# A change to a kernel

A Trainium2 kernel in raw Bass. Each change is traced through the code before it is run; then its result is given, and at the end why.

## The inputs

The reference program's inputs, by name, type and shape:

~~~text
x: float32 [3125, 64]
src: int32 [100000]
dst: int32 [100000]
edge_attr_128: float32 [100000, 128]
edge_attr_64: float32 [100000, 64]
edge_type_32: int32 [100000]
L0_gnn_relation_weight: float32 [32, 64, 64]
L0_gnn_res_w1: float32 [64, 64]
L0_gnn_res_w2: float32 [64, 64]
L2_gnn_W_f: float32 [256, 64]
L2_gnn_b_f: float32 [64]
L2_gnn_W_s: float32 [256, 64]
L2_gnn_b_s: float32 [64]
L3_gnn_W1l: float32 [64, 320]
L3_gnn_b1l: float32 [320]
L3_gnn_W1r: float32 [64, 320]
L3_gnn_b1r: float32 [320]
L3_gnn_att1: float32 [5, 64]
L3_gnn_bias1: float32 [64]
L3_gnn_W2l: float32 [64, 320]
L3_gnn_b2l: float32 [320]
L3_gnn_W2r: float32 [64, 320]
L3_gnn_b2r: float32 [320]
L3_gnn_att2: float32 [5, 64]
L3_gnn_bias2: float32 [64]
L3_gnn_Wfc: float32 [64, 64]
L3_gnn_bfc: float32 [64]
~~~

## The kernel

This version passes the check below. Parts that the changes do not touch are left out, as marked.

~~~python
from contextlib import ExitStack, contextmanager
import concourse.bass as bass
from concourse import mybir
P = 128
N, D = 3125, 64
E = 100000
R = 32
H = 5
HD = H * D
DE = 128
NB = N // 125
NR = P * NB
# ... lines 13 to 17 left out
K = 28
NCH = J // K
CE = 128
CS = 2 * CE
CH = EP // CS
# ... lines 23 to 33 left out
NC = EP // CW
# ... lines 35 to 42 left out
WR = 42
ZC = D + 2
ZH = H * ZC
TR = ZH + D
KC = 12
# ... lines 48 to 51 left out
CR, CQ = 112, J // 112
PN, BP = 4, 8
NP = 1568
assert NP >= J + N // PN + 1 and NP % (BP * NCH) == 0 and NP % CR == 0 and PN * R == P
# ... lines 56 to 63 left out
class Chain:
    def __init__(self, eng, sem):
        self.eng, self.sem, self.n, self.turn = eng, sem, 0, None
# ... lines 67 to 72 left out
    def wait(self, at=None):
        self.eng.wait_ge(self.sem, self.count() if at is None else at)
    def link(self, ins):
        self.mark(ins)
        self.wait()
    def begin(self, i, each):
        self.before, self.each, self.turn = self.n, each, i * each
    def end(self, turns):
        assert self.n - self.before == self.each, (self.n - self.before, self.each)
        self.n = self.before + self.each * turns
        self.turn = None
class Space:
# ... lines 85 to 94 left out
    def pool_sem(self, g, n):
        self.sems.append(g.pool_sems[n])
        return g.pool_sems[n]
# ... lines 98 to 112 left out
def setup(nc, g, a):
# ... lines 114 to 124 left out
    with phase(nc) as s:
# ... lines 126 to 137 left out
        rows = s.sem("rows")
        zeroed, zeros = s.sem("zeroed"), s.sem("zeros_stored")
        zerof = s.sb("zerof", [P, D])
        with nc.Block() as block:
# ... lines 142 to 166 left out
            def _(v):
# ... lines 168 to 186 left out
                v.wait_ge(rows, 1)
# ... lines 188 to 196 left out
            @block.tensor
            def _(pe):
                pe.wait_ge(made, 3)
                pe.wait_ge(split, 1)
                pe.matmul(psR[:, 0, 0:P], ones[:, :], diag[:, 0, :], start=True, stop=True)
                pe.matmul(psR[:, 1, 0:P], ones[:, :], diag[:, 1, :], start=True, stop=True).then_inc(rows, 1)
def gather_columns(pool, table, width, index, stage, buf, c, i, k, done, staged):
    c.link(pool.tensor_copy(stage[:, k, :], index[:, bass.ds((i * 2 + k) * K, K)]))
    pool.sem_inc(staged, 1)
    for j in range(K):
        pool.indirect_dma_start(buf[:, k, j, 0:width] if width == buf.shape[3] else buf[:, k, j, D:2 * D], None,
                                table, bass.IndirectOffsetOnAxis(stage[:, k, j:j + 1], 0)).then_inc(done[k], 16)
def first_tables(nc, g, a):
    g.hpST, g.same = g.pairs.sb("hpST", [P, J], i32), g.pairs.sb("same", [P, NP])
    g.pair_rel, g.pair_base = g.pairs.sb("pair_rel", [1, NP], i32), g.pairs.sb("pair_base", [1, NP // BP], i32)
    g.last_pair = g.pairs.sb("last_pair", [1, J], i32)
    g.colsT, g.iotaB = g.hot.sb("colsT", [P, 2, 2, S], bf16), g.hot.sb("iotaB", [P, P], bf16)
    PT = NP // CR
    with phase(nc) as t:
        w = t.sb("relw", [P, R * D])
        xT = t.sb("xT", [P, 2, P])
        stage = t.sb("stage", [P, 2, R, 2 * D])
# ... lines 219 to 236 left out
        first_i, first = t.sb("first_i", [CH // 7, 7], i32), t.sb("first", [CH // 7, 7])
        ones, iotaI = t.sb("ones", [P, P]), t.sb("iotaI", [P, P], i32)
        diag = t.sb("diag", [CH // 7, 7, CH // 7])
        win, begin = t.sb("win", [P, CH]), t.sb("begin", [P, CH])
# ... lines 241 to 243 left out
        before = t.sb("before", [P, max(SQ, PT) + 1, J], bf16)
# ... lines 245 to 252 left out
        got_rows, got_keys = t.pool_sem(g, 0), t.pool_sem(g, 1)
        chunks_of = lambda ap: ap.rearrange("(p q e) -> p q e", p=CR, e=CE)
        with nc.Block() as block:
# ... lines 256 to 285 left out
            def _(pool):
# ... lines 287 to 298 left out
                for q in range(SQ):
                    for n, name in enumerate(("src", "dst")):
                        pool.indirect_dma_start(raw[:, n, q, :], None, a[name].rearrange("(c e) -> c e", e=CS),
                                                bass.IndirectOffsetOnAxis(chG_i[:, q:q + 1], 0)).then_inc(got_rows, 16)
                pool.wait_ge(keys_out, 16)
                pool.wait_ge(chosen, 1)
                for t in range(PT):
                    pool.indirect_dma_start(keys[:, t, :], None, g.key_rows,
                                            bass.IndirectOffsetOnAxis(column_i[:, t:t + 1], 0)).then_inc(got_keys, 16)
# ... lines 308 to 312 left out
            def _(pe):
                for b in range(NB):
# ... lines 315 to 319 left out
                    for h in range(2):
                        if b >= 1:
                            pe.wait_ge(half_out[h], b)
                        for q in range(2):
                            end = pe.matmul(psH[:, h, q * 512:(q + 1) * 512], xT[:, b % 2, :],
                                            w[:, (2 * h + q) * 512:(2 * h + q + 1) * 512], start=True, stop=True)
                        end.then_inc(half_made[h], 1)
                    if b == 1:
                        pe.wait_ge(wide, 1)
                        for q in range(7):
                            at = (q % 4) * (CH // 7)
                            end = pe.matmul(psX[:, q // 4, at:at + CH // 7], ones[0:CH // 7, :], diag[:, q, :],
                                            start=True, stop=True)
                        end.then_inc(spread, 1)
                pe.wait_ge(hidden, 1)
                pe.wait_ge(cols, 1)
                for q in range(CQ):
                    end = pe.transpose(psX[:, q // 4, (q % 4) * CR:(q % 4 + 1) * CR], hps[:, q, :], g.ident[0:CR, 0:CR])
                end.then_inc(turned, 1)
# ... lines 339 to 349 left out
            def _(act):
# ... lines 351 to 355 left out
                def put_x(b):
                    if b >= 2:
                        act.wait_ge(hpx_out[b % 2], 16 * (b // 2))
                    act.activation(stage[:, b % 2, :, D:2 * D], g.x[:, b, :].unsqueeze(1).to_broadcast([P, R, D]),
# ... lines 360 to 362 left out
                for b in range(NB):
                    for h in range(2):
                        act.wait_ge(half_made[h], b + 1)
                        act.activation(stage[:, b % 2, h * (R // 2):(h + 1) * (R // 2), 0:D],
# ... lines 367 to 372 left out
                    act.dma_start(g.hpx[0:NR * R, :].rearrange("(p b r) c -> p b (r c)", b=NB, r=R)[:, b, :],
                                  stage[:, b % 2].rearrange("p r c -> p (r c)")).then_inc(hpx_out[b % 2], 16)
# ... lines 375 to 379 left out
            def _(v):
# ... lines 381 to 387 left out
                c.mark(v.tensor_copy(begin[:, :], chunk_i[:, :, :].rearrange("p q c -> p (q c)")))
                c.mark(v.tensor_copy(col[:, :], col_i[:, :]))
                c.mark(v.tensor_copy(pair[:, :], pair_i[:, :]))
                c.link(v.tensor_copy(first[:, :], first_i[:, :]))
                c.link(v.tensor_scalar(first[:, :], first[:, :], 1.0 / WD, -0.4, ALU.mult, ALU.add))
                c.link(v.tensor_scalar(first[:, :], first[:, :], WHOLE, -WHOLE, ALU.add, ALU.add))
                c.link(v.tensor_tensor(diag[:, :, :], first[:, :].unsqueeze(2).to_broadcast([CH // 7, 7, CH // 7]),
# ... lines 395 to 409 left out
                c.link(v.tensor_tensor(begin[:, :], begin[:, :], win[:, :], ALU.add))
                def chunks(out, bounds, at, rows, n):
                    c.link(v.tensor_tensor(before[0:rows, 0:n, 0:CH], bounds[0:rows, :].unsqueeze(1).to_broadcast([rows, n, CH]),
                                           at[:, :].unsqueeze(2).to_broadcast([rows, n, CH]), ALU.is_le))
                    c.link(v.tensor_reduce(out[:, :], before[0:rows, 0:n, 0:CH], X, ALU.add))
                    c.link(v.tensor_scalar(out[:, :], out[:, :], -1.0, None, ALU.add))
                chunks(chG, begin, stepG, SP, SQ)
# ... lines 417 to 429 left out
                chunks(chR, begin, stepR, SP, SQ + 1)
# ... lines 431 to 459 left out
                for q in range(CQ):
                    c.mark(v.tensor_copy(g.hpST[:, q:J:CQ], psX[:, q // 4, (q % 4) * CR:(q % 4 + 1) * CR]))
# ... lines 462 to 491 left out
        at = bass.ds(tile * TS + lo, n) if not isinstance(tile, int) else slice(tile * TS + lo, tile * TS + lo + n)
# ... lines 493 to 542 left out
        sp.wait_ge(self.moved, tile * self.NG + (self.NG + self.RING))
        at = bass.ds(tile * P, P) if not isinstance(tile, int) else slice(tile * P, (tile + 1) * P)
        sp.dma_start(self.g.adj[at, :], self.tile[:, r].rearrange("p a c -> p (a c)")).then_inc(self.stored[r], 16)
    def sp_end(self, sp, turns):
        for r in range(self.tiles):
            sp.wait_ge(self.stored[r], (turns + 1) * 16)
def relation_rows(nc, g, a):
    M = NP // BP // NCH
    PC, W = M * BP, BP * CE
    LAST = NCH // 2 - 1
    TB = 3
    UNIT_AT = {0: (0, 1), 3: (1, 0), 5: (1, 1), 7: (2, 0), 10: (2, 1), 12: (3, 0)}
    parts_at = [[divmod(q, Tiles.NG) for q in range(TB * Tiles.NG * n // (2 * M), TB * Tiles.NG * (n + 1) // (2 * M))]
                for n in range(2 * M)]
    assert M * BP * NCH == NP and TB * (NCH // 2) == NT and TB * Tiles.NG % Tiles.RING == 0
    with phase(nc) as s:
        stage, rows = s.sb("stage_i", [P, 2, K], i32), s.sb("rows_s", [P, 2, K, 2 * D])
        locs, near = s.sb("pair_loc", [P, 2, PC * CE], u8), s.sb("near", [P, 2, W], bf16)
        hot, window = s.sb("pair_hot", [P, 2, W]), s.sb("window", [P, 2, BP, D])
        run, same = s.sb("pair_run", [P, 2, PC, D]), s.sb("same_c", [P, 2, PC])
        lane_i, lane = s.sb("lane_i", [P, 1], i32), s.sb("lane", [P, 1])
        psP = s.ps("psP", [P, 2, BP * D])
        got = [s.pool_sem(g, k) for k in range(2)]
        two = lambda name: [s.sem(f"{name}{k}") for k in range(2)]
        locs_in, window_in, run_out, t_out, x_out = (two(n) for n in ("locs_in", "window_in", "run_out", "t_out", "x_out"))
        dve_c, copied, staged, numbered, laned, told = (
            s.sem(n) for n in ("dve_c", "copied", "staged", "numbered", "laned", "told"))
        paired, neared, hot_ready, chained = (s.sem(n) for n in ("paired", "neared", "hot_ready", "chained"))
        tiles = Tiles(nc, g, s, TB)
        batch = lambda i, n: i * (2 * M) + n
        blocks = g.hpx[0:NR * R, :].rearrange("(n r) c -> r n c", r=PN * R)
        with nc.Block() as block:
            @block.sync
            def _(sp):
# ... lines 577 to 584 left out
                def turn(i, first, last):
                    for k in range(2):
                        x = i * 2 + k
                        base = nc.values_load_multi_w_load_instructions(
                            g.pair_base[0:1, bass.ds(x * M, M)], engines=[mybir.EngineType.SP], min_val=0, max_val=NR // PN - BP,
                            skip_runtime_bounds_check_because="bounded where the table is made")[1]
                        for m in range(M):
                            n = k * M + m
                            sp.wait_ge(paired, batch(i, n) + 1)
                            sp.dma_start(window[:, n % 2], blocks[:, bass.ds(base[m], BP), 0:D]).then_inc(window_in[n % 2], 16)
                            if m == 2:
                                if not (last and k == 1):
                                    sp.wait_ge(hot_ready, x * M + 1)
                                    load_locs(x + 1, 1 - k)
                            if n == 2 and not first:
                                tiles.store(sp, i - 1, 2)
                            if n == 7:
                                tiles.store(sp, i, 0)
                            if n == 12:
                                tiles.store(sp, i, 1)
                            if m == 4 and not (first and k == 0):
                                store_runs(x - 1, 1 - k)
                load_locs(0, 0)
                turn(0, True, False)
                with sp.Fori(1, LAST) as i:
                    turn(i, False, False)
                turn(LAST, False, True)
                store_runs(NCH - 1, 1)
                tiles.store(sp, LAST, 2)
                tiles.sp_end(sp, NCH // 2)
                for k in range(2):
                    sp.wait_ge(run_out[k], (NCH // 2 + 1) * 16)
            @block.gpsimd
            def _(pool):
                c = Chain(pool, copied)
                pool.iota(lane_i[:, :], pattern=[[1, 1]], base=-1, channel_multiplier=-1).then_inc(numbered, 1)
                with pool.Fori(0, NCH // 2) as i:
                    c.begin(i, 2)
                    for k in range(2):
                        pool.wait_ge(t_out[k], i * 16 + 16)
                        pool.wait_ge(x_out[k], i * 16 + 16)
                        gather_columns(pool, g.hpx, 2 * D, g.hpST, stage, rows, c, i, k, got, staged)
                c.end(NCH // 2)
            @block.tensor
            def _(pe):
                tiles.pe_begin(pe)
                pe.sem_inc(paired, 2)
                with pe.Fori(0, NCH // 2) as i:
                    for n in range(2 * M):
                        k, m = divmod(n, M)
                        rel = nc.values_load_multi_w_load_instructions(
                            g.pair_rel[0:1, bass.ds(batch(i, n) * BP, BP)], engines=[mybir.EngineType.PE], min_val=0, max_val=BP - 1,
                            skip_runtime_bounds_check_because="bounded where the table is made")[1]
# ... lines 638 to 648 left out
            def _(act):
# ... lines 650 to 654 left out
                def pair_hots(i, n):
                    k, m = divmod(n, M)
# ... lines 657 to 662 left out
                def turn(i, last):
                    for n in range(2 * M):
                        k, m = divmod(n, M)
                        if n + 1 < 2 * M:
                            pair_hots(i, n + 1)
                        elif not last:
                            pair_hots(i + 1, 0)
                        for r, part in parts_at[n]:
                            tiles.move(act, i, r, part)
                        if m == M - 1:
                            x = i * 2 + k
                            act.wait_ge(got[k], i * (16 * K) + 16 * K)
                            act.dma_start(g.t_rows.rearrange("p (j c) -> p j c", c=D)[:, bass.ds(x * K, K), :],
                                          rows[:, k, :, 0:D]).then_inc(t_out[k], 16)
                            act.dma_start(g.x_src.rearrange("(j p) c -> p j c", p=P)[:, bass.ds(x * K, K), :],
                                          rows[:, k, :, D:2 * D]).then_inc(x_out[k], 16)
                pair_hots(0, 0)
                with act.Fori(0, LAST) as i:
                    turn(i, False)
                turn(LAST, True)
                for k in range(2):
                    act.wait_ge(t_out[k], (NCH // 2 + 1) * 16)
                    act.wait_ge(x_out[k], (NCH // 2 + 1) * 16)
            @block.vector
            def _(v):
# ... lines 688 to 695 left out
                def runs(i, n):
                    k, m = divmod(n, M)
# ... lines 698 to 708 left out
                def turn(i, last):
                    for n in range(2 * M):
                        runs(i, n)
                        if n in UNIT_AT and not (last and UNIT_AT[n][0] == TB):
                            r, half = UNIT_AT[n]
                            tiles.one_hots(c, v, i * TB + r, half)
                before = c.n
                with v.Fori(0, LAST) as i:
                    c.begin(i, len(UNIT_AT))
# ... lines 718 to 721 left out
                c.end(LAST)
                turn(LAST, True)
def relation_scores(nc, g):
    B, HK = 4, K // 2
    TURNS = NCH // B
    with phase(nc) as s:
        dst_z, ef, t = (s.sb(n, [P, B, K, D]) for n in ("dst_z", "ef", "t_z"))
        sc, sj, rows = s.sb("sc", [P, B, K]), s.sb("sj", [P, J]), s.sb("score_r", [CR, CQ, CE])
# ... lines 730 to 738 left out
        made, dve, degrees, total, before, sq, sqd = (
            s.sem(n) for n in ("made", "dve", "degrees", "total", "before", "sq", "sqd"))
# ... lines 741 to 751 left out
        with nc.Block() as block:
            @block.sync
            def _(sp):
                with sp.Fori(0, TURNS) as i:
# ... lines 756 to 763 left out
                sp.dma_start(g.score_rows[0].rearrange("(q r e) -> r q e", q=CQ, e=CE), rows[:, :, :]).then_inc(stored, 16)
# ... lines 765 to 778 left out
            def _(act):
                for k in range(B):
                    load_dst(act, mybir.EngineType.Activation, k, k, HK)
                def turn(i, last):
                    for k in range(B):
                        x = i * B + k
                        act.wait_ge(summed, x + (B + 1))
                        act.activation(ef[:, k], ef[:, k], ACT.Tanh).then_inc(tanh, 1)
                        if not last:
                            load_dst(act, mybir.EngineType.Activation, x + B, k, HK)
                with act.Fori(0, TURNS - 1) as i:
# ... lines 790 to 794 left out
            def _(v):
# ... lines 796 to 827 left out
                def turn(i, last):
                    for k in range(B):
                        if k + 1 < B:
                            add(i, k + 1)
                        elif not last:
                            add(i + 1, 0)
                        count(i, k)
                        reduce(i, k)
                add(0, 0)
                before_turns = c.n
                with v.Fori(0, TURNS - 1) as i:
                    c.begin(i, 2 * B)
# ... lines 840 to 843 left out
                c.end(TURNS - 1)
                turn(TURNS - 1, True)
                for h in range(2):
                    v.wait_ge(turned, h + 1)
                    lo, hi = (0, 4) if h == 0 else (4, CQ)
                    end = v.tensor_copy(rows[:, lo:hi, :], psS[0:CR, h, 0:(hi - lo) * CE].rearrange("r (q e) -> r q e", e=CE))
                end.then_inc(moved, 1)
                deg, cum, tot, start, has = (w[:, n, :] for n in range(5))
                t1, q, cross, end, t2 = (w[:, n, :] for n in range(5, 10))
# ... lines 853 to 864 left out
                c.link(v.tensor_scalar(end, cum, tot[:, 1:2], -1.0, ALU.add, ALU.add))
                c.mark(v.tensor_scalar(g.nothas[:, :], has, -1.0, 1.0, ALU.mult, ALU.add))
                c.link(v.scalar_tensor_tensor(start, deg, -1.0, end, ALU.mult, ALU.add))
                c.link(v.tensor_scalar(start, start, 1.0, None, ALU.add))
                c.link(v.tensor_scalar(q, end, 1.0 / J, -(0.5 - 0.5 / J), ALU.mult, ALU.add))
# ... lines 870 to 874 left out
                c.link(v.tensor_scalar(t2, end, -float(EP), None, ALU.add))
# ... lines 876 to 887 left out
            def _(pe):
# ... lines 889 to 892 left out
                with pe.Fori(0, NCH // 2) as i:
# ... lines 894 to 901 left out
                pe.wait_ge(scored, NCH)
                for q in range(CQ):
                    end = pe.transpose(psS[0:CR, q // 4, (q % 4) * CE:(q % 4 + 1) * CE], sj[:, q * CR:(q + 1) * CR], g.ident[:, :])
                    if q in (3, CQ - 1):
                        end.then_inc(turned, 1)
# ... lines 907 to 909 left out
def carry_over(nc, g, s, heads, first, last, out, combine):
# ... lines 911 to 917 left out
    with nc.Block() as block:
# ... lines 919 to 936 left out
        def _(pe):
            pe.transpose(ps[0:heads, 0, :], last, g.ident[:, :])
            pe.transpose(ps[0:heads, 1, :], first, g.ident[:, :]).then_inc(turned, 1)
# ... lines 940 to 942 left out
def softmax(nc, g, heads, selfs=None):
    for stage, combine in (("max", ALU.max), ("sum", ALU.add)):
        with phase(nc) as s:
# ... lines 946 to 951 left out
            with nc.Block() as block:
                @block.vector
                def _(v):
                    c = Chain(v, chain)
                    if stage == "max":
                        for n, m in enumerate((g.cont, g.Lm, g.Rm)):
                            c.link(v.tensor_scalar(pen[:, n, :], m[:, :], BIG, -BIG, ALU.mult, ALU.add))
                    for h in range(heads):
                        if stage == "max":
# ... lines 961 to 968 left out
            with nc.Block() as block:
                @block.vector
                def _(v):
                    c = Chain(v, chain)
                    c.n = (3 if stage == "max" else 0) + 5 * heads
                    if stage == "max":
# ... lines 975 to 995 left out
                if stage == "max":
# ... lines 997 to 1002 left out
def scan_columns(v, out, data, prev, cont, first, last):
    for f in range(first, last):
        end = v.tensor_tensor_scan(out[:, :, f], cont, data[:, :, f], prev[:, f:f + 1], ALU.mult, ALU.add)
    return end
class Sums:
# ... lines 1008 to 1035 left out
    def turn(self, act, i, k):
        act.wait_ge(self.scanned, i * 2 + k + 3)
        act.wait_ge(self.free[k], i + 1)
        act.activation(self.run[:, k], self.sums[:, k].rearrange("p c j -> p j c"), ACT.Copy).then_inc(self.ready, 1)
# ... lines 1040 to 1043 left out
    def store_all(self, eng):
        for k in range(2):
            eng.sem_inc(self.free[k], 1)
        with eng.Fori(0, NCH // 2) as i:
# ... lines 1048 to 1051 left out
def weighted_sums(nc, g):
    with phase(nc) as s:
        rows, ws = s.sb("rows", [P, 2, K, D]), s.sb("ws", [P, 2, K])
        sums = Sums(g, s, [s.pool_sem(g, k) for k in range(2)])
        flags = s.ps("flags_w", [P, 2, 512])
        got = [s.sem(f"got{k}") for k in range(2)]
        dve_c, weighted, relaid, firsts = s.sem("dve_c"), s.sem("weighted"), s.sem("relaid"), s.sem("firsts")
        zero, zeroed, zeros = s.sb("zero_rows", [P, (EP + NR) * D // P // 16]), s.sem("zeroed"), s.sem("zeros_stored")
        with nc.Block() as block:
            @block.sync
            def _(sp):
                with sp.Fori(0, NCH // 2) as i:
                    for k in range(2):
                        sp.wait_ge(relaid, i * 2 + k + 1)
                        sp.dma_start(rows[:, k].rearrange("p j c -> p (j c)"),
                                     g.x_src[0:EP, :].rearrange("(p j) c -> p (j c)", p=P)[:, bass.ds((i * 2 + k) * (K * D), K * D)]
                                     ).then_inc(got[k], 16)
            @block.vector
            def _(v):
                c = Chain(v, dve_c)
                sums.dve_begin(c, v)
                def weigh(i, k):
                    c.link(v.tensor_copy(ws[:, k, :], g.score[:, 0, bass.ds((i * 2 + k) * K, K)]))
                    v.wait_ge(got[k], i * 16 + 16)
                    v.tensor_tensor(rows[:, k], rows[:, k], ws[:, k, :].unsqueeze(2).to_broadcast([P, K, D]),
# ... lines 1077 to 1091 left out
                def turn(i, last):
                    weigh(i, 1)
                    scan(i, 0)
                    if not last:
                        weigh(i + 1, 0)
                    scan(i, 1)
                weigh(0, 0)
                before = c.n
                with v.Fori(0, NCH // 2 - 1) as i:
                    c.begin(i, 8)
# ... lines 1102 to 1105 left out
                c.end(NCH // 2 - 1)
                turn(NCH // 2 - 1, True)
                sums.dve_end(c, v)
            @block.scalar
            def _(act):
# ... lines 1111 to 1117 left out
                def relay(i, k):
# ... lines 1119 to 1123 left out
                    act.activation(sums.msg[:, k], rows[:, k].rearrange("p j c -> p c j"), ACT.Copy).then_inc(relaid, 1)
                def turn(i, last):
                    relay(i, 1)
                    sums.turn(act, i, 0)
                    if not last:
                        relay(i + 1, 0)
                    sums.turn(act, i, 1)
                relay(0, 0)
                with act.Fori(0, NCH // 2 - 1) as i:
# ... lines 1133 to 1139 left out
class NodeSums:
    def __init__(self, nc, g, s, out):
# ... lines 1142 to 1144 left out
        self.kept, self.got_e, self.got_c, self.chain = s.sem("kept"), s.pool_sem(g, 0), s.pool_sem(g, 1), s.sem("chain")
    def keep(self, sp):
        sp.dma_start(self.g.carry, self.carried[:, 0, :]).then_inc(self.kept, 16)
    def ends(self, pool, lo, hi):
        for b in range(lo, hi):
            pool.indirect_dma_start(self.out[:, b, :], None, self.g.scanned,
                                    bass.IndirectOffsetOnAxis(self.g.idxEnd[:, b:b + 1], 0)).then_inc(self.got_e, 16)
    def carries(self, pool):
        pool.wait_ge(self.kept, 16)
        for b in range(NB):
            pool.indirect_dma_start(self.part[:, b, :], None, self.g.carry,
                                    bass.IndirectOffsetOnAxis(self.g.idxCar[:, b:b + 1], 0)).then_inc(self.got_c, 16)
# ... lines 1157 to 1247 left out
def layernorm(v, c, data, tmp, stat, var_ready, std_ready, at=1):
# ... lines 1249 to 1258 left out
def root(act, stat, var_ready, std_ready, at=1):
# ... lines 1260 to 1344 left out
def propagate(nc, g, y, joins, scale, final):
    B = 3
    with phase(nc) as s:
# ... lines 1348 to 1353 left out
        join_in, joined, kept, scaled, low, high, split, got, chain = (
            s.sem("join_in"), s.sem("joined"), s.sem("kept"), s.sem("scaled"), s.sem("low"), s.sem("high"), s.sem("split"), s.pool_sem(g, 0), s.sem("chain"))
        halves = (slice(0, 13), slice(13, NB))
        with nc.Block() as block:
# ... lines 1358 to 1397 left out
            def _(v):
# ... lines 1399 to 1417 left out
                if final:
                    v.wait_ge(got, WD * 16)
# ... lines 1420 to 1438 left out
            def _(pool):
                for k in range(B):
                    pool.wait_ge(stored[k], (NT // B + 1) * 16)
                for q in range(WD):
                    pool.indirect_dma_start(y[0:NW // WD, q * WD:(q + 1) * WD, :].rearrange("p b c -> p (b c)"), None,
                                            g.step_rows.rearrange("(s d) c -> s (d c)", d=WD),
                                            bass.IndirectOffsetOnAxis(g.last_step[:, q:q + 1], 0)).then_inc(got, 16)
                pool.wait_ge(got, WD * 16)
def add_norm(nc, g, terms, first=None):
# ... lines 1448 to 1462 left out
def put_nodes(nc, g, h):
    with phase(nc) as s:
        put, sent, got = s.sem("put"), s.pool_sem(g, 0), s.pool_sem(g, 1)
        with nc.Block() as block:
# ... lines 1467 to 1470 left out
            def _(pool):
# ... lines 1472 to 1475 left out
                pool.indirect_dma_start(g.row_start[:, :], None, g.table,
                                        bass.IndirectOffsetOnAxis(g.row0[:, 0:1], 0)).then_inc(got, 16)
                pool.wait_ge(got, 16)
# ... lines 1479 to 1501 left out
def gated_convolution(nc, g, a):
# ... lines 1503 to 1505 left out
    with phase(nc) as s:
# ... lines 1507 to 1519 left out
        stage = s.sb("stage_i", [P, 2, K], i32)
# ... lines 1521 to 1531 left out
        got = [s.pool_sem(g, k) for k in range(2)]
        dve_c, pool_c, staged, w_in = s.sem("dve_c"), s.sem("pool_c"), s.sem("staged"), s.sem("w_in")
# ... lines 1534 to 1537 left out
        with nc.Block() as block:
# ... lines 1539 to 1555 left out
                def turn(i, last):
                    load_edges(i, 0)
                    load_starts(i, 1)
                    load_edges(i, 1)
                    if not last:
                        load_starts(i + 1, 0)
                    sums.store(sp, i, 0)
                    sp.wait_ge(sums.stored[0], i * 16 + 16)
                    sp.sem_inc(sums.free[0], 1)
# ... lines 1565 to 1578 left out
            def _(pe):
# ... lines 1580 to 1582 left out
                with pe.Fori(0, NCH // 2) as i:
                    for n in range(2 * NG + 1):
                        if n < 2 * NG:
                            k, m = divmod(n, NG)
                            if m == 0:
                                pe.wait_ge(spread[k], i + 2)
                                pe.wait_ge(got[k], i * (16 * K) + 16 * K)
# ... lines 1590 to 1593 left out
                        if n >= 1:
                            q = n - 1
                            k, m = divmod(q, NG)
# ... lines 1597 to 1610 left out
            def _(act):
# ... lines 1612 to 1616 left out
                def turn(i, first):
                    for n in range(2 * NG + 2):
                        if n == 4 and not first:
                            sums.turn(act, i - 1, 1)
                            sums.store(act, i - 1, 1)
                        if n == NG + 5:
                            sums.turn(act, i, 0)
                            act.wait_ge(sums.stored[1], i * 16 + 16)
                            act.sem_inc(sums.free[1], 1)
                        if n < 2 * NG:
                            act.wait_ge(turned, grp(i, 0, n) + ahead)
                            act.wait_ge(made, grp(i, 0, n) + (ahead - 2))
                            act.activation(bothT[:, n % 2], psB[:, n % 2], ACT.Copy).then_inc(both_out, 1)
                        if 1 <= n <= 2 * NG:
                            q = n - 1
                            act.wait_ge(made, grp(i, 0, q) + ahead)
                            if q >= 4:
                                act.wait_ge(low, grp(i, 0, q - 4) + 1)
                            act.activation(la[:, q % 4], psZ[:, q % 4], ACT.Abs).then_inc(chained, 1)
                            act.wait_ge(chained, i * (4 * NG) + 2 * q + 1)
                            act.activation(la[:, q % 4], la[:, q % 4], ACT.Exp, scale=-1.0).then_inc(chained, 1)
                            act.wait_ge(chained, i * (4 * NG) + 2 * q + 2)
                            act.activation(la[:, q % 4], la[:, q % 4], ACT.Ln, bias=1.0).then_inc(logs, 1)
                        if n >= 2:
                            q = n - 2
                            act.wait_ge(low, grp(i, 0, q) + 1)
                            act.activation(gate[:, q % 4], gate[:, q % 4], ACT.Exp).then_inc(sig, 1)
                turn(0, True)
                with act.Fori(1, NCH // 2) as i:
                    turn(i, False)
                sums.turn(act, NCH // 2 - 1, 1)
                sums.store(act, NCH // 2 - 1, 1)
                act.wait_ge(sums.stored[1], (NCH // 2 + 1) * 16)
            @block.vector
            def _(v):
# ... lines 1652 to 1657 left out
                def spread_starts(i, k, part, parts):
# ... lines 1659 to 1662 left out
                    end = scan_columns(v, both[:, k], starts[:, k], both[:, 1 - k, K - 1, 0:D], cont_row,
                                       D * part // parts, D * (part + 1) // parts)
                    if part == parts - 1:
                        c.link(end)
                        v.sem_inc(spread[k], 1)
                def multiply(i, q):
                    k, m = divmod(q, NG)
# ... lines 1670 to 1678 left out
                def turn(i, last):
                    for n in range(2 * NG + 3):
                        if 0 <= n - 1 < SPR:
                            spread_starts(i, 1, n - 1, SPR)
                        if 0 <= n - NG - 1 < SPR and not last:
                            spread_starts(i + 1, 0, n - NG - 1, SPR)
                        if n >= 3:
                            multiply(i, n - 3)
                        if 1 <= n <= 2 * NG:
                            q = n - 1
                            v.wait_ge(logs, grp(i, 0, q) + 1)
                            if q >= 2:
                                v.wait_ge(multiplied, grp(i, 0, q - 2))
                            v.scalar_tensor_tensor(gate[:, q % 4], psZ[:, q % 4, :, 0:D], 0.0, la[:, q % 4, :, 0:D],
                                                   ALU.min, ALU.subtract)
                            v.scalar_tensor_tensor(core[:, q % 2], psZ[:, q % 4, :, D:2 * D], 0.0, la[:, q % 4, :, D:2 * D],
                                                   ALU.max, ALU.add).then_inc(low, 1)
                spread_starts(0, 0, 0, 1)
                before = c.n
                with v.Fori(0, NCH // 2 - 1) as i:
                    c.begin(i, 12)
# ... lines 1700 to 1703 left out
                c.end(NCH // 2 - 1)
                turn(NCH // 2 - 1, True)
# ... lines 1706 to 1741 left out
def window_steps(g, a, t, psW, psT):
    first_i, first = t.sb("wfirst_i", [NC // 2, 2], i32), t.sb("wfirst", [NC // 2, 2])
    ones, iotaI = t.sb("wones", [P, P]), t.sb("wiotaI", [P, WN], i32)
    diag, begin = t.sb("wdiag", [NC // 2, 2, NC // 2]), t.sb("wbegin", [P, NC])
    chunk_i, step_i = t.sb("wchunk_i", [P, 2, NC // 2], i32), t.sb("wstep_i", [LP, LQ], i32)
    before = t.sb("wbefore", [LP, LQ, NC], bf16)
# ... lines 1748 to 1751 left out
    got = t.pool_sem(g, 2)
# ... lines 1753 to 1768 left out
    def gather(pool):
        pool.wait_ge(chosen, 1)
        for q in range(LQ):
            pool.indirect_dma_start(raw[:, q, :], None, a["dst"].rearrange("(c e) -> c e", e=CW),
                                    bass.IndirectOffsetOnAxis(chI[:, 0, q:q + 1], 0)).then_inc(got, 16)
        pool.wait_ge(got, LQ * 16)
# ... lines 1775 to 1786 left out
    def vector(v):
# ... lines 1788 to 1792 left out
        c.mark(v.tensor_copy(begin[:, :], chunk_i[:, :, :].rearrange("p q c -> p (q c)")))
        c.mark(v.tensor_scalar(g.pen_node[:, :], g.has[:, :], BIG, -BIG, ALU.mult, ALU.add))
        c.link(v.tensor_copy(first[:, :], first_i[:, :]))
        c.link(v.tensor_scalar(first[:, :], first[:, :], 1.0 / WN, -0.48, ALU.mult, ALU.add))
        c.link(v.tensor_scalar(first[:, :], first[:, :], WHOLE, -WHOLE, ALU.add, ALU.add))
        c.link(v.tensor_tensor(diag[:, :, :], first[:, :].unsqueeze(2).to_broadcast([NC // 2, 2, NC // 2]),
# ... lines 1799 to 1801 left out
        c.link(v.tensor_tensor(begin[:, :], begin[:, :], psW[:, 0:NC], ALU.add))
        c.link(v.tensor_tensor(before[:, :, :], begin[0:LP, :].unsqueeze(1).to_broadcast([LP, LQ, NC]),
# ... lines 1804 to 1824 left out
def edge_tables(g, a, t, psP, psT):
# ... lines 1826 to 1843 left out
    got = t.pool_sem(g, 3)
# ... lines 1845 to 1869 left out
    def gather(pool):
        pool.wait_ge(chosen, 1)
        pool.indirect_dma_start(dstX_i[:, :], None, a["dst"].rearrange("(c e) -> c e", e=CE),
                                bass.IndirectOffsetOnAxis(cx_i[:, 0:1], 0)).then_inc(got, 16)
        pool.indirect_dma_start(srcX_i[:, :], None, a["src"].rearrange("(c e) -> c e", e=CE),
                                bass.IndirectOffsetOnAxis(cx_i[:, 0:1], 0)).then_inc(got, 16)
        pool.wait_ge(got, 32)
# ... lines 1877 to 1955 left out
def gat_edges(nc, g, h, selfs):
    G = 2
    NG = KC // G
    SLOTS = 4
    KS = 2 * KC // SLOTS
    GS = KS // G
    with phase(nc) as s:
        stage = s.sb("stage_i", [P, SLOTS, KS], i32)
        rows, near = s.sb("rows_p", [P, SLOTS, KS, TR]), s.sb("near", [3 * WR, KC * CE], bf16)
# ... lines 1965 to 1974 left out
        got = [s.pool_sem(g, k) for k in range(SLOTS)]
        dve_c, staged, put, parts_in, cleared = (
            s.sem(n) for n in ("dve_c", "staged", "x_put", "parts_in", "cleared"))
# ... lines 1978 to 1987 left out
        with nc.Block() as block:
            @block.sync
            def _(sp):
                sp.dma_start(g.node_rows.rearrange("(p b) c -> p b c", b=NB)[:, :, ZH:TR], h[:, :, :]).then_inc(put, 16)
                for k in range(SLOTS):
                    sp.dma_start(stage[:, k, :], g.srcT[:, k * KS:(k + 1) * KS]).then_inc(index_in[k], 16)
# ... lines 1994 to 2007 left out
                def load_index(i, k):
                    at = bass.ds(i * (SLOTS * KS) + k * KS, KS)
                    sp.dma_start(stage[:, k, :], g.srcT[:, at]).then_inc(index_in[k], 16)
                def store(i, k, last):
                    sp.wait_ge(got[k], i * (16 * KS) + 16 * KS)
                    if not last:
                        load_index(i + 1, k)
                    sp.dma_start(g.x_src.rearrange("(j p) c -> p j c", p=P)[:, bass.ds(i * (SLOTS * KS) + k * KS, KS), :],
                                 rows[:, k, :, ZH:TR]).then_inc(stored[k], 16)
                load_locs(0, 0)
                with sp.Fori(0, NK // 2 - 1) as i:
# ... lines 2019 to 2030 left out
            def _(pool):
# ... lines 2032 to 2034 left out
                pool.wait_ge(put, 16)
                for k in range(2):
                    pool.wait_ge(tab_put[k], 16 * ((NB + 1 - k) // 2))
                with pool.Fori(0, NK // 2) as i:
                    for k in range(SLOTS):
                        pool.wait_ge(index_in[k], i * 16 + 16)
                        pool.wait_ge(used[k], i + 1)
                        pool.wait_ge(stored[k], i * 16 + 16)
                        pool.sem_inc(staged, 1)
                        for j in range(KS):
                            pool.indirect_dma_start(rows[:, k, j, :], None, g.node_rows,
                                                    bass.IndirectOffsetOnAxis(stage[:, k, j:j + 1], 0)).then_inc(got[k], 16)
            @block.tensor
            def _(pe):
                for b in range(NB):
                    if b >= 2:
                        pe.wait_ge(n_ready, b - 1)
                    pe.transpose(psZ[0:D, 3, b % 2, 0:P], h[:, b, :], g.ident[:, :]).then_inc(n_turned, 1)
                    pe.wait_ge(n_ready, b + 1)
                    if b == 0:
# ... lines 2055 to 2064 left out
                with pe.Fori(0, NK // 2) as i:
                    for n in range(2 * NG):
                        k, m = divmod(n, NG)
# ... lines 2068 to 2077 left out
            def _(act):
# ... lines 2079 to 2092 left out
                with act.Fori(0, NK // 2) as i:
# ... lines 2094 to 2101 left out
            def _(v):
# ... lines 2103 to 2116 left out
                def turn(i, last):
                    for n in range(2 * NG + 2):
                        if n < 2 * NG:
                            k, m = divmod(n, NG)
                            v.wait_ge(made, grp(i, n) + 2 * NG)
                            slot, at = divmod(n, GS)
                            if at == 0:
                                v.wait_ge(got[slot], i * (16 * KS) + 16 * KS)
                            here = psZ[:, n % 4, :, 0:ZH]
                            v.tensor_tensor(here, here, rows[:, slot, at * G:(at + 1) * G, 0:ZH], ALU.add).then_inc(added, 1)
                        if 1 <= n <= 2 * NG:
                            q = n - 1
                            v.wait_ge(added, grp(i, q))
                            if q % GS == GS - 1:
                                v.sem_inc(used[q // GS], 1)
                            v.wait_ge(scored, grp(i, q))
                            v.scalar_tensor_tensor(lz[:, q % 2], psZ[:, q % 4, :, 0:ZH], 0.0,
                                                   att.unsqueeze(1).to_broadcast([P, G, ZH]), ALU.max, ALU.mult).then_inc(prod, 1)
                        if n >= 2:
                            q = n - 2
                            k, m = divmod(q, NG)
                            v.wait_ge(prod, grp(i, q) + 4)
                            v.tensor_reduce(sc[:, k, m * G:(m + 1) * G, :], lz[:, q % 2].rearrange("p g (h c) -> p g h c", c=ZC),
                                            X, ALU.add).then_inc(scored, 1)
                            if m == NG - 1:
                                v.wait_ge(scored, grp(i, q) + 2)
                                c.link(v.tensor_copy(g.sj[:, :, bass.ds((i * 2 + k) * KC, KC)], sc[:, k].rearrange("p j h -> p h j")))
# ... lines 2144 to 2148 left out
                with v.Fori(0, NK // 2 - 1) as i:
                    c.begin(i, 2)
# ... lines 2151 to 2154 left out
                c.end(NK // 2 - 1)
# ... lines 2156 to 2209 left out
def gat_peaks(nc, g):
    with phase(nc) as s:
# ... lines 2212 to 2231 left out
        with nc.Block() as block:
# ... lines 2233 to 2251 left out
            def _(sp):
                rows = lambda t: t.rearrange("(p j) h -> p (j h)", p=P)
                sp.wait_ge(copied, 1)
                sp.dma_start(rows(g.peaks[0:EP, :]), peaks[:, :, :].rearrange("p j h -> p (j h)")).then_inc(kept, 16)
                sp.wait_ge(exped, 1)
                sp.dma_start(rows(g.edge_weight), weight[:, :, :].rearrange("p j h -> p (j h)")).then_inc(kept, 16)
                sp.wait_ge(kept, 32)
def gat_sums(nc, g, acc, peak):
    PIECE, AHEAD, OWN = 28, 2, 4
    with phase(nc) as s:
# ... lines 2262 to 2271 left out
        got_p = s.pool_sem(g, 0)
# ... lines 2273 to 2282 left out
        with nc.Block() as block:
            @block.sync
            def _(sp):
# ... lines 2286 to 2290 left out
                with sp.Fori(0, turns) as i:
# ... lines 2292 to 2297 left out
            def _(act):
# ... lines 2299 to 2308 left out
                def turn(i, first):
                    at = pick(mybir.EngineType.Activation, 0, i * (2 * U))
                    for k in range(2):
                        lay(i * 2 + k, k, at)
                        if first:
                            act.wait_ge(stepped[k], 1)
                        else:
                            copy(i - 1, k)
                        for j in range(OWN, U):
                            load_x(act, k, j, at[k * U + j])
# ... lines 2319 to 2323 left out
                with act.Fori(AHEAD, turns) as i:
# ... lines 2325 to 2328 left out
            def _(pool):
# ... lines 2330 to 2332 left out
                def turn(i):
                    at = pick(mybir.EngineType.Pool, 1, i * (2 * U))
                    for k in range(2):
                        pool.wait_ge(copied, i * 2 + k + 3)
                        for j in range(U):
                            here = acc[:, bass.ds(at[k * U + j], WC)]
                            pool.wait_ge(added, i * (2 * U) + k * U + (j + 2 * U))
                            pool.tensor_tensor(here, here, part[:, k, j * WC:(j + 1) * WC], ALU.add).then_inc(added, 1)
                for n in range(NB // 2):
                    turn(n)
                    for b in (2 * n, 2 * n + 1):
                        pool.indirect_dma_start(peak[:, b, :], None, g.peaks,
                                                bass.IndirectOffsetOnAxis(g.idxEnd[:, b:b + 1], 0)).then_inc(got_p, 16)
                pool.indirect_dma_start(peak[:, NB - 1, :], None, g.peaks,
                                        bass.IndirectOffsetOnAxis(g.idxEnd[:, NB - 1:NB], 0)).then_inc(got_p, 16)
                with pool.Fori(NB // 2, turns) as i:
# ... lines 2349 to 2352 left out
            def _(pe):
                for k in range(2):
                    pe.sem_inc(stepped[k], 1)
                with pe.Fori(0, turns) as i:
# ... lines 2357 to 2366 left out
            def _(v):
# ... lines 2368 to 2380 left out
                def turn(i, last):
                    for k in range(2):
                        weigh(i, k)
                        if not (last and k == 1):
                            v.wait_ge(weighed, i * 2 + k + 2)
                            mark(i * 2 + k + 1, 1 - k)
                mark(0, 0)
                with v.Fori(0, turns - 1) as i:
# ... lines 2389 to 2475 left out
def build(nc, a, out):
# ... lines 2477 to 2480 left out
    g.hpx = scratch("hpx", (NR * R, 2 * D))
# ... lines 2482 to 2595 left out
~~~

## The check

Each version is built for the chip and then run in the instruction-level simulator with its race detector on. The run must end, and the outputs must be finite and agree with the reference within bounds. A version can fail by a data race, a semaphore race, a deadlock, NaN or inf, wrong values, a read of memory that it has not written, or a refusal by the build. The simulator fills memory that was never written with NaN and refuses most reads of bytes that still belong to an earlier tile.

## Change 1, to the kernel above

~~~diff
--- before.py
+++ after.py
@@ -204,6 +204,9 @@
     c.link(pool.tensor_copy(stage[:, k, :], index[:, bass.ds((i * 2 + k) * K, K)]))
     pool.sem_inc(staged, 1)
     for j in range(K):
+        if j and j % 4 == 0:
+            pool.wait_ge(done[k], i * (16 * K) + 16 * (j - 3))
+            pool.sem_inc(staged, 1)
         pool.indirect_dma_start(buf[:, k, j, 0:width] if width == buf.shape[3] else buf[:, k, j, D:2 * D], None,
                                 table, bass.IndirectOffsetOnAxis(stage[:, k, j:j + 1], 0)).then_inc(done[k], 16)
 def first_tables(nc, g, a):
@@ -2042,6 +2045,9 @@
                         pool.wait_ge(stored[k], i * 16 + 16)
                         pool.sem_inc(staged, 1)
                         for j in range(KS):
+                            if j and j % 3 == 0:
+                                pool.wait_ge(got[k], i * (16 * KS) + 16 * (j - 2))
+                                pool.sem_inc(staged, 1)
                             pool.indirect_dma_start(rows[:, k, j, :], None, g.node_rows,
                                                     bass.IndirectOffsetOnAxis(stage[:, k, j:j + 1], 0)).then_inc(got[k], 16)
             @block.tensor
~~~

### Trace

1. Diff, in order.
 - Hunk 1, `gather_columns`: before DMA `j` for j = 4, 8, ..., 24, the pool queue gains `pool.wait_ge(done[k], i * (16 * K) + 16 * (j - 3))` and `pool.sem_inc(staged, 1)`. It touches `done[k]` (`got[k]` in `relation_rows`) and `staged`. The DMAs, `buf` and `stage` are unchanged.
 - Hunk 2, `gat_edges`: KS = 2*12/4 = 6, so only j = 3 gains `pool.wait_ge(got[k], i * (16 * KS) + 16 * (j - 2))` and a `staged` increment. It touches `got[k]` for four slots.

2. Can the new thresholds be reached? K = 28. In trip i = 0 at j = 4, four DMAs have been issued, worth 64, and the wait asks for 16. At j = 24, 384 have been issued and it asks for 336. In a middle trip i = 5, the base is 5*448 = 2240. At j = 4 the target is 2256 and up to 2304 has been issued. In the last trip i = 13 (NCH = 784/28 = 28, so 14 trips), the base is 5824 and j = 24 asks for 6160 out of 6208. Every target is below what earlier instructions on the same queue supply, so the wait always ends.

3. Does the base hold at the start of a trip? `pool.wait_ge(t_out[k], i * 16 + 16)` precedes the gathers. The scalar engine issues the `t_out[k]` store only after `act.wait_ge(got[k], i * (16 * K) + 16 * K)`. For i = 1 the pool therefore starts with `got[k]` at exactly 448, all 28 DMAs landed. Increments of two trips do not mix.

4. Which increments can meet the wait inside one trip? At i = 0, k = 0, j = 4, DMAs 0, 1, 2 and 3 are all in flight, each with `.then_inc(done[k], 16)` on one semaphore. Nothing waits between them: the `c.link` wait comes before DMA 0. The Trainium skill's page on DMA says that DMAs through one engine or queue are not ordered in completion, and that the 16 of a DMA issued from GpSimd, as these gathers are, is made of 16 separate +1 writes. When two in flight share a semaphore, a later one's early increments can fill the count. Value 16 can thus be 16 from DMA 0, or parts from DMAs 0 to 3. The threshold names no particular DMA.

5. Does a later wait clear this? At j = 8 the target is 80 with 128 issued: again three DMAs' worth is optional. Each new target in `gather_columns` stays 48 below the issued total, so none of these waits is a full drain. The old waits printed here differ: `act.wait_ge(got[k], ... + 16 * K)`, `pool.wait_ge(got, WD * 16)` and `pool.wait_ge(got, 32)` all ask for the whole total. Some stores that do overlap use alternating semaphores, such as `hpx_out[b % 2]`. Nothing printed makes 16 unambiguous, and this is a wait that different increments can meet.

6. Is data harmed by the early pass? The new wait guards no read: the next DMA writes a fresh `buf[:, k, j]`, and `stage` was complete after `c.link`. Consumers still wait for 448. Values stay right and no memory race arises; only the semaphore rule is broken.

7. Does the extra `staged` increment upset a waiter? No printed line waits on `staged`. Per chunk it now rises by 7 instead of 1, to 196 over 28 chunks. The `c.begin(i, 2)` count is on `copied`, and the new lines call neither `mark` nor `link`, so the assertion in `end` holds. Some lines of these phases are left out, so a hidden waiter is not judged.

8. `gat_edges`, j = 3: slot k has DMAs 0, 1 and 2 in flight, 48 issued, and the target is i*96 + 16. The slot's previous trip is complete, since `store` waits `got[k]` at i*96 + 96 before its DMA raises `stored[k]`. Three DMAs can again supply the 16, which repeats step 4. Different slots use different semaphores and do not mix.

9. Build concerns: `sem_inc` and `wait_ge` with a loop-variable value are already used on the pool queue inside `Fori`. No buffer is added or enlarged.

10. Weighing: there is no deadlock, no changed data and no new operand. The fault occurs on the first trip of the first gather in `relation_rows`: a threshold of 16 with four unordered increments of 16 outstanding. A race detector that follows semaphores would be expected to report it there. The remaining doubt is whether it treats gathers on one pool queue as completing in order. The forecast is a semaphore race.

Verdict before the run: it fails with a semaphore race (chance of passing: 22 in 100).

### Result

The version failed with a semaphore race.

~~~text
SemaphoreRace: Pool (I-1678) waits for semaphore $100 pool_dma0 >= 16, which can be met by Pool (I-1663) (incremented it to 16) and also by Pool (I-1672) (incremented it to 64): on hardware the wait may pass after either.
~~~

## Trying a fix

Steps 4 and 8 found this: `pool_dma0` is `done[k]`, 16 is the target at j = 4, and I-1663 and I-1672 are gathers of that group. Each wait must count every increment issued, so both targets become `16 * j`; the grouping and `staged` increments stay.

~~~diff
--- before.py
+++ after.py
@@ -206,5 +206,5 @@
     for j in range(K):
         if j and j % 4 == 0:
-            pool.wait_ge(done[k], i * (16 * K) + 16 * (j - 3))
+            pool.wait_ge(done[k], i * (16 * K) + 16 * j)
             pool.sem_inc(staged, 1)
         pool.indirect_dma_start(buf[:, k, j, 0:width] if width == buf.shape[3] else buf[:, k, j, D:2 * D], None,
@@ -2047,5 +2047,5 @@
                         for j in range(KS):
                             if j and j % 3 == 0:
-                                pool.wait_ge(got[k], i * (16 * KS) + 16 * (j - 2))
+                                pool.wait_ge(got[k], i * (16 * KS) + 16 * j)
                                 pool.sem_inc(staged, 1)
                             pool.indirect_dma_start(rows[:, k, j, :], None, g.node_rows,
~~~

At j = 4 the wait asks for all 64 issued, and at j = 3 in `gat_edges` for all 48. Only the complete group can meet it, and later gathers are ordered after the wait. The targets equal what the same queue has already issued, so no deadlock follows. No space is added. The small remaining risk is a left-out waiter on `staged`, or an unprinted use of the gather semaphores. Chance of passing: 91 in 100.

The patched version passed the check.

The pass confirms that waiting for every gather issued removes the reported ambiguity; the patched version was not run on a chip. The cure orders more than needed: each group drains before the next starts, so the overlap of up to three older gathers with new ones is given up. The `gat_edges` edit mends a second place, but no run tested it alone. Left-out waiters on `staged` stay unread.

## Why change 1 failed

Among DMAs on one semaphore, an increment that a wait for at least a count leaves out is safe only when it is ordered after the wait or after the increments that the wait counts. At j = 4 gathers 1 to 3 are ordered after neither: the Trainium skill's DMA page states that DMAs through one queue are not ordered in completion, and the message names the first and the fourth gather as both able to meet 16. Before the change, the printed waits on these gathers asked for the full total.

On a chip the early pass is possible, but no printed data depends on it: the next gather writes another column. Only the intended limit on gathers in flight weakens. Not run on a chip.

The trace in hindsight. The forecast was right, and step 4 decided it. Recounted: 336 against 384 at j = 24, 6160 against 6208 in the last trip, and 80 against 128 at j = 8 all hold. The result settles the doubt in step 10: the checker does not take gathers on one pool queue as completing in order. Step 7 left hidden waiters on `staged` open; the patched version keeps the extra increments and passes. Step 8's second instance, three gathers against 16, was not reported; the patched version raises that target to 48 above the trip's base.

To carry over. When a throttling wait is added among DMAs that share one semaphore, compare its target with the total issued so far on that semaphore. A target below that total is safe only where every increment left out is ordered after the wait or after the increments counted. Where the DMAs are not so ordered, wait for the full count, or, to keep groups overlapping, rotate semaphores by group and wait for the full count on each.
